# A change to a kernel

A Trainium2 kernel in raw Bass. Each change is traced through the code before it is run; then its result is given, and at the end why.

## The inputs

From the reference program:

~~~python
kernel_name = 'mk_adaln_ffn_d1_seqx_r2_1dd338'
~~~

The reference program's inputs, by name, type and shape:

~~~text
x: float32 [4, 1024, 512]
cond_512: float32 [4, 256]
L0_cond_W: float32 [1536, 512]
L0_cond_b: float32 [512]
L0_ffn_w1: float32 [2048, 512]
L0_ffn_b1: float32 [2048]
L0_ffn_w2: float32 [512, 2048]
L0_ffn_b2: float32 [512]
~~~

## The kernel

This version passes the check below. Parts that the changes do not touch are left out, as marked.

~~~python
from contextlib import ExitStack
import concourse.bass as bass
from concourse import mybir
ALU = mybir.AluOpType
ACT = mybir.ActivationFunctionType
AX = mybir.AxisListType
F32 = mybir.dt.float32
F32R = mybir.dt.float32r
BF16 = mybir.dt.bfloat16
I32 = mybir.dt.int32
I16 = mybir.dt.int16
I8 = mybir.dt.int8
U8 = mybir.dt.uint8
P = 128
TB = 512
EPS = 1e-8
LOWEST = -3.0e38
INT_EDGE = 2.0 ** 31
BANKS = 8
CONDB_AT, B1_AT = 64, 128
def adaln_quantized_ffn(nc, x, cond, cond_w, cond_b, w1, b1, w2, b2, out):
    B, S, D = x.shape
    C = cond.shape[1]
    F = w1.shape[0]
    T = B * S
    NB = T // TB
    KD = D // P
    FT = F // P
    TJ = TB // P
    KC = 2 * KD
    CK = C // P
    Q = P // 4
    SLOTS = NB // 2
    FQ = FT // 4
    WC = 4 * D
# ... lines 36 to 43 stand in the diff
    spill = nc.dram_tensor("hidden_spill", [SLOTS, P, HB], F32, kind="Internal").ap()
    with ExitStack() as ctx:
        def sb(name, shape, dt=F32, stack=ctx):
            return stack.enter_context(nc.sbuf_tensor(name, shape, dt))
        def sem(name):
            return ctx.enter_context(nc.semaphore(name))
        ident = sb("ident", [P, P])
        ident_bf = sb("ident_bf", [P, P], BF16)
        ones_col = sb("ones_col", [P, 1])
        fold = sb("fold", [P, B])
        condb_col = sb("condb_col", [P, KD])
        b1_col = sb("b1_col", [P, FT])
        xsum = sb("xsum", [P, NB * KD])
        raw_max = sb("raw_max", [P, NB * KD])
        bias1 = sb("bias1", [P, KD, B])
        bias1_inv = sb("bias1_inv", [P, KD, B])
        top1 = sb("top1", [P, B, KD])
        col = sb("col", [P, 1])
        s_in = sb("s_in", [P, 1])
        s_in_inv = sb("s_in_inv", [P, 1])
        wmax = sb("wmax", [P, 2, 4])
        winv = sb("winv", [P, 2, 4])
        sw1 = sb("sw1", [P, FT])
        sw2 = sb("sw2", [P, KD])
        s1 = sb("s1", [P, FT])
        s1_inv = sb("s1_inv", [P, FT])
        qb1 = sb("qb1", [P, FT])
        qb1_t = sb("qb1_t", [P, FT])
        qb1_i = sb("qb1_i", [P, FT], I32)
        hmax = sb("hmax", [P, FT])
        htop = sb("htop", [P, FT])
        s_h = sb("s_h", [P, 1])
        s_h_inv = sb("s_h_inv", [P, 1])
        s_quant = sb("s_quant", [P, FT])
        s2_b = sb("s2_b", [P, D])
        b2_b = sb("b2_b", [P, D])
        steps = sb("steps", [P, 2, 4, TB], I16)
        w1_t = sb("w1_t", [P, FT, KD, P], BF16)
        w2_t = sb("w2_t", [P, FT, D], BF16)
# ... lines 83 to 99 stand in the diff
        b1_rows = rows[0:FT, C + P:C + 2 * P]
        bias_in = rows[:, 0:(KD + CK) * Q].rearrange("p (k q) -> p k q", q=Q)
        act_q = pool_r[:, :].bitcast(BF16)
        x_res = pool_r
        w_in = pool_q[:, :].rearrange("p (b c) -> p b c", b=2)
        hid_q = [w1_t[:, :, :, :].rearrange("p f k q -> p f (k q)"),
                 pool_q[:, :].bitcast(BF16).rearrange("p (f t) -> p f t", t=TB)]
        bias_parts = steps[:, 0, 0:2, :].bitcast(F32).rearrange("p a b -> p (a b)")
        diag = steps[:, 1, 3, :].bitcast(F32)[:, 0:P]
        b2_tmp = steps[:, 1, 0:2, :].bitcast(F32).rearrange("p a b -> p (a b)")
# ... lines 110 to 117 stand in the diff
        rows_landed = sem("rows_landed")
        b2_landed = sem("b2_landed")
        w_landed = [sem("w_landed0"), sem("w_landed1")]
        zeroed = sem("zeroed")
        ident_ready = sem("ident_ready")
        dve_step = sem("dve_step")
        cols_turned = sem("cols_turned")
        cw_hi_ready = sem("cw_hi_ready")
        cw_lo_ready = sem("cw_lo_ready")
        x_turned = sem("x_turned")
        hi_ready = sem("hi_ready")
        lo_ready = sem("lo_ready")
        rel_done = sem("rel_done")
        rel_taken = sem("rel_taken")
        winv_ready = sem("winv_ready")
# ... lines 133 to 139 stand in the diff
        parts_ready = sem("parts_ready")
        top_ready = sem("top_ready")
        top_spread = sem("top_spread")
        last_peaked = sem("last_peaked")
        last_taken = sem("last_taken")
        s_in_ready = sem("s_in_ready")
        act_steps_ready = sem("act_steps_ready")
        first_act_ready = sem("first_act_ready")
# ... lines 148 to 150 left out
        sw2_copied = sem("sw2_copied")
# ... lines 152 to 155 left out
        xres_landed = [sem("xres_landed0"), sem("xres_landed1")]
# ... lines 157 to 160 left out
        y_done = sem("y_done")
        y_taken = sem("y_taken")
        sums_ready = sem("sums_ready")
        stored = [sem("stored0"), sem("stored1")]
        last_pieces = [(j, bank[TJ + j], slice(0, D)) for j in range(TJ - 1)]
        last_pieces += [(TJ - 1, bank[BANKS - 1], slice(0, D // 2)), (TJ - 1, bank[0], slice(D // 2, D))]
        block = ctx.enter_context(nc.Block())
# ... lines 168 to 176 stand in the diff
                if chunks is w1_chunks:
                    dst = dst.rearrange("p (j d) -> p j d", j=4)
                    src = src.rearrange("a p j d -> (a p) j d")
# ... lines 180 to 228 stand in the diff
                    sp.wait_ge(spilled[par], 16 + 16 * FQ * it)
                    for q in range(FQ):
                        sp.wait_ge(h_taken, BANKS + FT * n + 4 * (q + 1))
                        sp.dma_start(
                            spill[bass.ds(n, 1), :, q * 4 * TB:(q + 1) * 4 * TB].rearrange("a p c -> (a p) c"),
                            hidden[:, bass.ds(n * HB + q * 4 * TB, 4 * TB)]).then_inc(spilled[par], 16)
# ... lines 235 to 241 stand in the diff
                sp.wait_ge(reloaded[par], 16 + 16 * FQ * it)
                for q in range(FQ):
                    sp.wait_ge(hid_ready, 2 + FQ * n + q + 1)
                    sp.dma_start(
                        hidden[:, bass.ds(n * HB + q * 4 * TB, 4 * TB)],
                        spill[bass.ds(n, 1), :, q * 4 * TB:(q + 1) * 4 * TB].rearrange("a p c -> (a p) c")
# ... lines 248 to 255 stand in the diff
                for par in range(2):
                    n = 2 * it + par
# ... lines 258 to 272 stand in the diff
            sp.wait_ge(stored[1], 16 * (SLOTS - 1 + len(last_pieces)))
        @block.gpsimd
        def _(pool):
            pool.memset(ident[:, :], 0.0).then_inc(zeroed, 1)
            pool.memset(ident_bf[:, :], 0.0).then_inc(zeroed, 1)
            pool.wait_ge(zeroed, 2)
# ... lines 279 to 338 stand in the diff
                               start=(k < 4), stop=(k >= KC - 4))
# ... lines 340 to 346 stand in the diff
                mm = pe.matmul(XT[3][:, k * B:(k + 1) * B], bias_parts[:, k * P:(k + 1) * P], fold[:, :],
# ... lines 348 to 366 stand in the diff
            def product1(n, ft):
                pe.wait_ge(h_taken, FT * n + ft + 1)
                for k in range(KD):
                    mm = pe.matmul(bank[ft % BANKS][:, :], w1_t[:, ft, k, :],
                                   act_q[:, bass.ds(n * (KD * TB) + k * TB, TB)],
                                   start=(k == 0), stop=(k == KD - 1))
                mm.then_inc(h_done, 1)
            pe.wait_ge(h_taken, BANKS)
# ... lines 375 to 381 stand in the diff
            for k in range(1, KD):
                pe.wait_ge(first_act_ready, k + 2)
                for ft in range(BANKS):
                    mm = pe.matmul(bank[ft][:, :], w1_t[:, ft, k, :], act_q[:, k * TB:(k + 1) * TB],
                                   start=False, stop=(k == KD - 1))
                    if k == KD - 1:
                        mm.then_inc(h_done, 1)
            for ft in range(BANKS, FT):
                product1(0, ft)
            for blocks in ((1, SLOTS), (SLOTS, NB)):
                with pe.Fori(*blocks) as n:
                    pe.wait_ge(act_q_ready, 1 + n + 1)
# ... lines 394 to 400 stand in the diff
            pe.sem_inc(y_done, 1)
            def product2(n, par, tiles, first=False):
                for ft in range(FT):
                    if first and 0 < ft < 4:
                        pe.wait_ge(first_hid_ready, ft + 2)
                    elif not (first and ft == 0) and ft % 4 == 0:
                        pe.wait_ge(hid_ready, 2 + FQ * n + ft // 4 + 1)
                    for j in tiles:
                        if first and ft == 0 and j % 2 == 0:
                            pe.wait_ge(first_hid_ready, j // 2 + 1)
                        mm = pe.matmul(bank[TJ * par + j][:, :], hid_q[par][:, ft, j * P:(j + 1) * P],
                                       w2_t[:, ft, :], start=(ft == 0), stop=(ft == FT - 1))
                mm.then_inc(y_done, 1)
            for n in range(2):
                pe.wait_ge(y_taken, n + 1)
                product2(n, n, range(TJ), first=(n == 0))
            with pe.Fori(1, NB // 2 - 1) as it:
                for par in range(2):
                    pe.wait_ge(y_taken, 2 * it + par + 1)
                    product2(2 * it + par, par, range(TJ))
            pe.wait_ge(y_taken, NB - 2 + 1)
            product2(NB - 2, 0, range(TJ))
            pe.wait_ge(y_taken, NB - 1 + 1)
            for i, (j, y_bank, cols) in enumerate(last_pieces):
                if i == TJ:
                    pe.wait_ge(y_taken, NB + 1)
                for ft in range(FT):
                    if i == 0 and ft % 4 == 0:
                        pe.wait_ge(hid_ready, 2 + FQ * (NB - 1) + ft // 4 + 1)
                    mm = pe.matmul(y_bank[:, cols], hid_q[1][:, ft, j * P:(j + 1) * P], w2_t[:, ft, cols],
                                   start=(ft == 0), stop=(ft == FT - 1))
# ... lines 432 to 476 stand in the diff
                for k in range(KD):
                    ins = act.activation(act_steps[:, k * TB:(k + 1) * TB],
                                         raw[:, bass.ds((n * KD + k) * TB, TB)], ACT.Identity,
                                         scale=s_in_inv[:, 0:1], bias=bias1_inv[:, k, bass.ds(b, 1)])
                ins.then_inc(act_steps_ready, 1)
                act.wait_ge(act_steps_ready, SLOTS + 1 + n + 1)
                act.activation(act_q[:, bass.ds(n * (KD * TB), KD * TB)], act_steps, ACT.Copy
                               ).then_inc(act_q_ready, 1)
            quantize_act(1, 0)
            with act.Fori(1, B) as b:
                for par in range(2):
                    quantize_act(2 * b + par, b)
            def quantize_hidden(n, slot, q):
                act.wait_ge(hid_ready, FQ * n + q + 1)
                for f in range(4):
                    ft = 4 * q + f
                    ins = act.activation(steps[:, q % 2, f, :], hidden[:, bass.ds(slot * HB + ft * TB, TB)],
                                         ACT.Copy, scale=s_quant[:, ft:ft + 1])
                ins.then_inc(steps_ready, 1)
            act.wait_ge(s_h_ready, 1)
            act.activation(s_quant[:, :], s1[:, :], ACT.Copy, scale=s_h_inv[:, 0:1]).then_inc(s_quant_ready, 1)
            act.wait_ge(s_quant_ready, 1)
            act.sem_inc(steps_ready, 1)
# ... lines 500 to 503 left out
            with act.Fori(2, SLOTS) as slot:
                for q in range(FQ):
                    quantize_hidden(slot, slot, q)
            with act.Fori(0, SLOTS // 2) as it:
                for par in range(2):
                    slot = 2 * it + par
                    act.wait_ge(reloaded[par], 16 + 16 * FQ * (it + 1))
                    for q in range(FQ):
                        quantize_hidden(SLOTS + slot, slot, q)
        @block.vector
        def _(dve):
            done = [0]
            def step(ins):
                done[0] += 1
                ins.then_inc(dve_step, 1)
                dve.wait_ge(dve_step, done[0])
            def mark(ins):
# ... lines 521 to 610 stand in the diff
                                      ).then_inc(mean_ready, 1)
# ... lines 612 to 625 stand in the diff
                all_tops = XT[0][:, 0:P]
                step(dve.tensor_scalar(all_tops, all_tops, 1.0 / 255.0, EPS / 255.0, ALU.mult, ALU.max,
# ... lines 628 to 634 stand in the diff
            for i, (k, cols) in enumerate([(0, slice(0, HALF)), (0, slice(HALF, TB))]
                                          + [(k, slice(0, TB)) for k in range(1, KD)]):
                at = slice(k * TB + cols.start, k * TB + cols.stop)
                step(dve.tensor_scalar(steps[:, 1, k, cols], raw[:, at], bias1[:, k, 0:1],
                                       s_in_inv[:, 0:1], ALU.add, ALU.mult))
                dve.tensor_scalar(act_q[:, at], steps[:, 1, k, cols], 0.0, 255.0,
                                  ALU.max, ALU.min).then_inc(first_act_ready, 1)
                if i == 0:
                    dve.wait_ge(last_taken, 1)
                    dve.sem_inc(h_taken, BANKS)
                if i == 1:
                    dve.tensor_scalar(bias1_inv[:, :, :], bias1[:, :, :], s_in_inv[:, 0:1], None, ALU.mult
                                      ).then_inc(s_in_ready, 1)
            dve.sem_inc(act_steps_ready, 1)
            def rounded(value, as_int, kept):
                step(dve.tensor_copy(as_int, value))
                step(dve.tensor_scalar(kept, value, -INT_EDGE, INT_EDGE, ALU.max, ALU.min))
                step(dve.tensor_tensor(value, value, kept, ALU.subtract))
                step(dve.tensor_tensor(value, value, as_int, ALU.add))
            step(dve.tensor_scalar(s1[:, :], sw1[:, :], s_in[:, 0:1], None, ALU.mult))
            step(dve.reciprocal(s1_inv[:, :], s1[:, :]))
            step(dve.tensor_tensor(qb1[:, :], b1_col[:, :], s1_inv[:, :], ALU.mult))
            rounded(qb1[:, :], qb1_i[:, :], qb1_t[:, :])
            def take_h(n, slot, spill_wait):
                if spill_wait is None:
                    dve.wait_ge(act_steps_ready, 1 + SLOTS * slot)
                else:
                    dve.wait_ge(*spill_wait)
                dve.wait_ge(h_taken, BANKS + FT * n)
                for ft in range(FT):
                    dve.wait_ge(h_done, FT * n + ft + 1)
                    dve.tensor_scalar(hidden[:, bass.ds(slot * HB + ft * TB, TB)], bank[ft % BANKS][:, :],
                                      qb1[:, ft:ft + 1], hmax[:, ft:ft + 1], ALU.add, ALU.max,
                                      accum_out=hmax[:, ft:ft + 1]).then_inc(h_taken, 1)
            with dve.Fori(0, SLOTS) as slot:
                take_h(slot, slot, None)
            dve.wait_ge(b2_landed, 16)
            dve.wait_ge(sw2_copied, 1)
            step(dve.reciprocal(b2_tmp, s2_b[:, :]))
            step(dve.tensor_tensor(b2_b[:, :], b2_b[:, :], b2_tmp, ALU.mult))
            with dve.Fori(0, SLOTS // 2) as it:
                for par in range(2):
                    slot = 2 * it + par
                    take_h(SLOTS + slot, slot, (spilled[par], 16 + 16 * FQ * (it + 1)))
            dve.wait_ge(h_taken, BANKS + FT * NB)
# ... lines 680 to 682 left out
            dve.sem_inc(s_h_ready, 1)
            dve.sem_inc(hid_ready, 2)
# ... lines 685 to 691 left out
            def finish_last():
                for i, (j, y_bank, cols) in enumerate(last_pieces):
# ... lines 694 to 696 left out
                    dve.tensor_tensor(xs, xs, y, ALU.add).then_inc(y_taken, 1)
            def finish(n, par, slot, landed, casts=()):
                xs = [x_res[:, bass.ds(slot * WC + j * D, D)] for j in range(TJ)]
                ys = [bank[TJ * par + j][:, :] for j in range(TJ)]
                dve.wait_ge(xres_landed[par], landed)
                for j in range(TJ):
                    dve.tensor_tensor(xs[j], xs[j], b2_b[:, :], ALU.add).then_inc(sums_ready, 1)
                dve.wait_ge(y_done, n + 2)
                for j in range(TJ):
                    dve.tensor_tensor(ys[j], ys[j], s2_b[:, :], ALU.mult).then_inc(sums_ready, 1)
                for q in casts:
                    cast_hidden(n + 2, q, par)
                for j in range(TJ):
                    dve.wait_ge(sums_ready, 2 * TJ * n + TJ + j + 1)
                    ins = dve.tensor_tensor(xs[j], xs[j], ys[j], ALU.add)
                ins.then_inc(y_taken, 1)
            dve.sem_inc(y_taken, 1)
# ... lines 714 to 719 left out
            dve.sem_inc(hid_ready, 1)
# ... lines 721 to 725 left out
            dve.sem_inc(y_taken, 1)
# ... lines 727 to 739 left out
            dve.wait_ge(xres_landed[1], 16 * SLOTS)
# ... lines 741 to 743 left out
            dve.wait_ge(dve_step, x_summed)
# ... lines 745 to 766 left out
~~~

## The check

Each version is built for the chip and then run in the instruction-level simulator with its race detector on. The run must end, and the outputs must be finite and agree with the reference within bounds. A version can fail by a data race, a semaphore race, a deadlock, NaN or inf, wrong values, a read of memory that it has not written, or a refusal by the build. The simulator fills memory that was never written with NaN and refuses most reads of bytes that still belong to an earlier tile.

## Change 1, to the kernel above

~~~diff
--- before.py
+++ after.py
@@ -36,8 +36,14 @@
     HALF = TB // 2
     HB = FT * TB
     assert S == 2 * TB and D == TB and F == WC and NB == 2 * B == 2 * KD and NB % 4 == 0
-    x_blocks = x.rearrange("b s d -> (b s) d").rearrange("(n p j) d -> n p (j d)", p=P, j=TJ)
-    out_blocks = out.rearrange("b s d -> (b s) d").rearrange("(n p j) d -> n p (j d)", p=P, j=TJ)
+    R = 32
+    CG = P // R
+    TQ = TB // R
+    assert CG == KD
+    x_blocks = x.rearrange("b s d -> (b s) d").rearrange("(n j p) d -> n p j d", p=P, j=TJ)
+    x_squares = x.rearrange("b s d -> (b s) d").rearrange("(n q i) (c e) -> n c i q e", q=TQ, i=R, c=CG)
+    out_blocks = out.rearrange("b s d -> (b s) d").rearrange("(n j p) d -> n p j d", p=P, j=TJ)
+    cw_turned = cond_w.rearrange("(g p k) o -> g p k o", p=P, k=KD)
     cw_rows = cond_w.rearrange("(k p) o -> p k o", p=P)
     w1_chunks = w1.rearrange("(c j p) d -> c p j d", p=P, j=4)
     w2_chunks = w2.rearrange("(c p) f -> c p f", p=P)
@@ -83,17 +89,19 @@
         pool_r = sb("pool_r", [P, NB * 1024])
         pool_q = sb("pool_q", [P, 2 * WC])
         with ExitStack() as first:
-            x_in = sb("x_in", [P, 2, TJ, D], F32, first)
+            x_in = sb("x_in", [P, 2, TJ * D], F32, first)
             x_hi = sb("x_hi", [P, 2, KD, TB], F32R, first)
             x_lo = sb("x_lo", [P, 2, KD, TB], F32R, first)
             cw_hi = sb("cw_hi", [P, KD, D], F32R, first)
             cw_lo = sb("cw_lo", [P, KD, D], F32R, first)
         hidden = sb("hidden", [P, SLOTS * HB])
         raw = hidden[:, 2 * HB:4 * HB]
+        x_t = raw[:, (NB - 1) * KD * TB:NB * KD * TB].rearrange("p (k t) -> p k t", k=KD)
         cw_in = pool_r[:, 0:KD * D].rearrange("p (k o) -> p k o", k=KD)
         cw_rest = pool_r[:, KD * D:3 * KD * D].rearrange("p (k o) -> p k o", k=KC)
         w_steps = pool_r[:, 3 * KD * D:3 * KD * D + WC // 4].bitcast(I8)
-        w_bf = pool_r[:, 3 * KD * D + WC // 4:3 * KD * D + WC // 4 + WC // 2].bitcast(BF16)
+        w_bf = [pool_r[:, 3 * KD * D + WC // 4:3 * KD * D + WC // 4 + WC // 2].bitcast(BF16),
+                pool_r[:, 0:WC // 2].bitcast(BF16)]
         rows = pool_r[:, 15 * WC // 4:4 * WC]
         cond_rows = rows[0:B, 0:C].rearrange("b (k p) -> b k p", k=CK)
         condb_rows = rows[0:KD, C:C + P]
@@ -110,8 +118,8 @@
         steps_u8 = steps[:, :, :, :].bitcast(U8).rearrange("p a b t -> p (a b t)")
         bank = [ctx.enter_context(nc.psum_tensor(f"bank{i}", [P, 512], F32)) for i in range(BANKS)]
         XT = bank[0:4]
-        REL = bank[4:6]
-        x0_landed = sem("x0_landed")
+        REL = bank[4:8]
+        x0_landed = [sem(f"x0_landed{j}") for j in range(TJ)]
         x_landed = [sem("x_landed0"), sem("x_landed1")]
         cw_landed = [sem(f"cw_landed{k}") for k in range(KD)]
         rest_landed = sem("rest_landed")
@@ -133,7 +141,7 @@
         sw_ready = sem("sw_ready")
         w_steps_ready = sem("w_steps_ready")
         w_bf_ready = sem("w_bf_ready")
-        w_turned = sem("w_turned")
+        w_turned = [sem("w_turned0"), sem("w_turned1")]
         cols_taken = sem("cols_taken")
         mean_ready = sem("mean_ready")
         bias_done = sem("bias_done")
@@ -168,9 +176,9 @@
         @block.sync
         def _(sp):
             def load_x(n, par):
-                sp.dma_start(x_in[:, par, :, :].rearrange("p j d -> p (j d)"),
-                             x_blocks[bass.ds(n, 1), :, :].rearrange("a p c -> (a p) c")
-                             ).then_inc(x_landed[par], 16)
+                for c in range(CG):
+                    sp.dma_start(x_in[c * R:(c + 1) * R, par, :].rearrange("i (q e) -> i q e", q=TQ),
+                                 x_squares[n, c, :, :, :]).then_inc(x_landed[par], 16)
             def load_w(chunks, n, par):
                 dst = w_in[:, par, :]
                 src = chunks[bass.ds(n, 1)]
@@ -180,49 +188,40 @@
                 else:
                     src = src.rearrange("a p f -> (a p) f")
                 sp.dma_start(dst, src).then_inc(w_landed[par], 16)
-            def load_half(h, landed):
-                half = slice(h * TJ // 2, (h + 1) * TJ // 2)
-                sp.dma_start(x_in[:, 0, half, :].rearrange("p j d -> p (j d)"),
-                             x_blocks[0, :, half.start * D:half.stop * D]).then_inc(landed, 16)
-            def load_cw(chunks):
-                for k in chunks:
-                    sp.dma_start(cw_in[:, k, :], cw_rows[:, k, :]).then_inc(cw_landed[k], 16)
-            load_half(0, x0_landed)
-            load_cw(range(KD // 2))
-            load_half(1, x_landed[0])
-            sp.dma_start(cond_rows, cond.rearrange("b (k p) -> b k p", p=P)).then_inc(rows_landed, 16)
-            sp.dma_start(condb_rows, cond_b.rearrange("(k p) -> k p", p=P)).then_inc(rows_landed, 16)
-            sp.dma_start(b1_rows, b1.rearrange("(k p) -> k p", p=P)).then_inc(rows_landed, 16)
-            load_cw(range(KD // 2, KD))
-            load_x(1, 1)
+            for j in range(TJ):
+                sp.dma_start(x_in[:, 0, j * D:(j + 1) * D], x_blocks[0, :, j, :]).then_inc(x0_landed[j], 16)
+            sp.dma_start(x_in[:, 1, :].rearrange("p (j d) -> p j d", d=D), x_blocks[1]).then_inc(x_landed[1], 16)
             load_w(w1_chunks, 0, 0)
-            load_w(w1_chunks, 1, 1)
             for par in range(2):
                 sp.sem_inc(spilled[par], 16)
                 sp.sem_inc(reloaded[par], 16)
             def turn_w(n):
-                sp.wait_ge(w_bf_ready, 1 + n + 1)
+                sp.wait_ge(w_bf_ready, n + 1)
                 if n < KD:
                     dst = w1_t[:, 4 * n:4 * n + 4, :, :].rearrange("p f k q -> p (f k) q")
                 else:
                     dst = w2_t[:, :, (n - KD) * P:(n - KD + 1) * P]
-                sp.dma_start_transpose(dst, w_bf).then_inc(w_turned, 16)
-            for n in range(2):
-                sp.wait_ge(x_turned, KD * (n + 1))
-                load_x(n + 2, n)
-                sp.wait_ge(w_steps_ready, 4 * (n + 1))
-                load_w(w1_chunks, n + 2, n)
-                if n == 1:
-                    sp.dma_start(cw_rest, cw_rows[:, KD:3 * KD, :]).then_inc(rest_landed, 16)
+                sp.dma_start_transpose(dst, w_bf[n % 2]).then_inc(w_turned[n % 2], 16)
+            sp.wait_ge(x_turned, KD)
+            load_x(2, 0)
+            load_w(w1_chunks, 1, 1)
+            for n in range(NB):
+                if n + 3 < NB:
+                    sp.wait_ge(x_turned, KD * (n + 2))
+                    load_x(n + 3, (n + 1) % 2)
+                if n + 2 < NB:
+                    sp.wait_ge(w_steps_ready, 4 * (n + 1))
+                    if n + 2 < KD:
+                        load_w(w1_chunks, n + 2, n % 2)
+                    else:
+                        load_w(w2_chunks, n + 2 - KD, n % 2)
+                turn_w(n)
+                if n == 2:
+                    sp.dma_start(cw_rest[:, 0:KD, :], cw_turned[1]).then_inc(rest_landed, 16)
+                if n == 3:
+                    sp.dma_start(cw_rest[:, KD:KC, :], cw_rows[:, 2 * KD:3 * KD, :]).then_inc(rest_landed, 16)
+                if n == 5:
                     sp.dma_start(b2_b[:, :], b2.partition_broadcast(P)).then_inc(b2_landed, 16)
-                turn_w(n)
-            for n in range(2, NB):
-                if n + 2 < NB:
-                    sp.wait_ge(x_turned, KD * (n + 1))
-                    load_x(n + 2, n % 2)
-                    sp.wait_ge(w_steps_ready, 4 * (n + 1))
-                    load_w(w2_chunks, n - 2, n % 2)
-                turn_w(n)
             with sp.Fori(0, SLOTS // 2) as it:
                 for par in range(2):
                     n = 2 * it + par
@@ -235,7 +234,8 @@
             for i in range(SLOTS):
                 sp.wait_ge(h_done, FT * (2 * i + 2))
                 sp.wait_ge(xres_landed[i % 2], 16 * (i // 2))
-                sp.dma_start(x_res[:, i * WC:(i + 1) * WC], x_blocks[i + SLOTS]).then_inc(xres_landed[i % 2], 16)
+                sp.dma_start(x_res[:, i * WC:(i + 1) * WC].rearrange("p (j d) -> p j d", d=D), x_blocks[i + SLOTS]
+                             ).then_inc(xres_landed[i % 2], 16)
             for par in range(2):
                 sp.wait_ge(spilled[par], 16 + 16 * FQ * SLOTS // 2)
             def reload(n, it, par):
@@ -248,8 +248,9 @@
                     ).then_inc(reloaded[par], 16)
             def store(n, slot, blk, par):
                 sp.wait_ge(y_taken, 2 + n + 1)
-                sp.dma_start(out_blocks[bass.ds(blk, 1), :, :].rearrange("a p c -> (a p) c"),
-                             x_res[:, bass.ds(slot * WC, WC)]).then_inc(stored[par], 16)
+                sp.dma_start(out_blocks[bass.ds(blk, 1), :, :, :].rearrange("a p j d -> (a p) j d"),
+                             x_res[:, bass.ds(slot * WC, WC)].rearrange("p (j d) -> p j d", d=D)
+                             ).then_inc(stored[par], 16)
             with sp.Fori(0, SLOTS // 2) as it:
                 for par in range(2):
                     reload(2 * it + par, it, par)
@@ -258,15 +259,15 @@
                     store(n, n, n + SLOTS, par)
                     sp.wait_ge(stored[par], 16 * (it + 1))
                     sp.wait_ge(xres_landed[par], 16 * (SLOTS // 2 + it))
-                    sp.dma_start(x_res[:, bass.ds(n * WC, WC)],
-                                 x_blocks[bass.ds(n, 1), :, :].rearrange("a p c -> (a p) c")
+                    sp.dma_start(x_res[:, bass.ds(n * WC, WC)].rearrange("p (j d) -> p j d", d=D),
+                                 x_blocks[bass.ds(n, 1), :, :, :].rearrange("a p j d -> (a p) j d")
                                  ).then_inc(xres_landed[par], 16)
             for n in range(SLOTS - 1):
                 store(n + SLOTS, n, n, n % 2)
             n = SLOTS - 1
             for i, (j, _, cols) in enumerate(last_pieces):
                 sp.wait_ge(y_taken, 2 + NB - 1 + i + 1)
-                sp.dma_start(out_blocks[n, :, j * D + cols.start:j * D + cols.stop],
+                sp.dma_start(out_blocks[n, :, j, cols],
                              x_res[:, n * WC + j * D + cols.start:n * WC + j * D + cols.stop]
                              ).then_inc(stored[1], 16)
             sp.wait_ge(stored[0], 16 * SLOTS)
@@ -279,60 +280,81 @@
             for m in (ident, ident_bf):
                 pool.affine_select(out=m[:, :], in_=m[:, :], compare_op=ALU.not_equal, fill=1.0, base=0,
                                    pattern=[[-1, P]], channel_multiplier=1).then_inc(ident_ready, 1)
+            for n in range(2, NB):
+                for k in range(KD):
+                    pool.wait_ge(hi_ready, KD * n + k + 1)
+                    pool.tensor_tensor(x_lo[:, n % 2, k, :], x_t[:, k, :], x_hi[:, n % 2, k, :].bitcast(F32),
+                                       ALU.subtract).then_inc(lo_ready, 1)
         @block.tensor
         def _(pe):
             pe.wait_ge(ident_ready, 2)
             def keep_warm(products, moving, free_bank):
                 for _ in range(products):
                     pe.matmul(free_bank[:, 0:moving.shape[-1]], ident_bf[:, :], moving, start=True, stop=True)
-            def turn_x(n, it, par):
-                pe.wait_ge(x_landed[par], 16 * (it + 1))
-                for k in range(KD):
-                    pe.wait_ge(lo_ready, KD * (n - 1) + k + 1)
-                    for j in range(TJ):
-                        mm = pe.transpose(XT[k][:, j * P:(j + 1) * P], x_in[:, par, j, k * P:(k + 1) * P],
-                                          ident[:, :])
-                    mm.then_inc(x_turned, 1)
-            def relation(n, par, ot):
-                pe.wait_ge(rel_taken, KD * n + ot + 1)
+            def turned_by_pe(n, j, k):
+                return pe.transpose(XT[k][:, j * P:(j + 1) * P],
+                                    x_in[:, n, j * D:(j + 1) * D].rearrange("p (r k) -> p k r", k=KD)[:, k, :],
+                                    ident[:, :])
+            def product(n, k, ot, w, v):
+                return pe.matmul(REL[ot][:, :], w[:, k, ot * P:(ot + 1) * P], v[:, n % 2, k, :],
+                                 start=(k == 0 and w is cw_hi and v is x_hi),
+                                 stop=(k == KD - 1 and w is cw_lo))
+            def relation(n, ot):
+                pe.wait_ge(rel_taken, KD * (n - 1) + ot + 1)
                 for k in range(KD):
                     if ot == 0:
                         pe.wait_ge(lo_ready, KD * n + k + 1)
-                        pe.wait_ge(cw_lo_ready, k + 1)
-                    for m, (w, v) in enumerate(((cw_hi, x_hi), (cw_hi, x_lo), (cw_lo, x_hi))):
-                        mm = pe.matmul(REL[ot % 2][:, :], w[:, k, ot * P:(ot + 1) * P], v[:, par, k, :],
-                                       start=(k == 0 and m == 0), stop=(k == KD - 1 and m == 2))
+                    for w, v in ((cw_hi, x_hi), (cw_hi, x_lo), (cw_lo, x_hi)):
+                        mm = product(n, k, ot, w, v)
                 mm.then_inc(rel_done, 1)
-            for h, landed in enumerate((x0_landed, x_landed[0])):
-                keep_warm((20, 9)[h], ident_bf[:, :], REL[0])
-                pe.wait_ge(landed, 16)
+            keep_warm(26, ident_bf[:, :], REL[0])
+            for j in range(TJ):
+                pe.wait_ge(x0_landed[j], 16)
                 for k in range(KD):
-                    for j in range(h * TJ // 2, (h + 1) * TJ // 2):
-                        mm = pe.transpose(XT[k][:, j * P:(j + 1) * P], x_in[:, 0, j, k * P:(k + 1) * P],
-                                          ident[:, :])
-                    if h == 1:
+                    mm = turned_by_pe(0, j, k)
+                    if j == TJ - 1:
                         mm.then_inc(x_turned, 1)
+                keep_warm(3, ident_bf[:, :], REL[1])
+            for k in range(KD - 1):
+                pe.wait_ge(cw_hi_ready, k + 1)
+                pe.wait_ge(hi_ready, k + 1)
+                for ot in range(KD):
+                    product(0, k, ot, cw_hi, x_hi)
+                pe.wait_ge(cw_lo_ready, k + 1)
+                for ot in range(KD):
+                    product(0, k, ot, cw_lo, x_hi)
+                pe.wait_ge(lo_ready, k + 1)
+                for ot in range(KD):
+                    product(0, k, ot, cw_hi, x_lo)
             pe.wait_ge(rows_landed, 48)
-            turned = bank[7]
+            turned = bank[0]
             for k in range(CK):
                 pe.transpose(turned[:, k * B:(k + 1) * B], cond_rows[:, k, :], ident[0:B, 0:B])
             pe.transpose(turned[:, CONDB_AT:CONDB_AT + KD], condb_rows, ident[0:KD, 0:KD])
             pe.transpose(turned[:, B1_AT:B1_AT + FT], b1_rows, ident[0:FT, 0:FT]).then_inc(cols_turned, 1)
-            with pe.Fori(0, NB // 2 - 1) as it:
-                for par in range(2):
-                    n = 2 * it + par
-                    relation(n, par, 0)
-                    turn_x(n + 1, it + par, 1 - par)
-                    for ot in range(1, KD):
-                        relation(n, par, ot)
-            n = NB - 2
-            relation(n, 0, 0)
-            turn_x(n + 1, NB // 2 - 1, 1)
-            for ot in range(1, KD):
-                relation(n, 0, ot)
+            k = KD - 1
+            pe.wait_ge(cw_hi_ready, KD)
+            pe.wait_ge(hi_ready, KD)
+            for ot in range(KD):
+                product(0, k, ot, cw_hi, x_hi)
+            pe.wait_ge(lo_ready, KD)
+            pe.wait_ge(cw_lo_ready, KD)
+            for ot in range(KD):
+                product(0, k, ot, cw_hi, x_lo)
+                product(0, k, ot, cw_lo, x_hi).then_inc(rel_done, 1)
+                if ot == 0:
+                    pe.wait_ge(x_landed[1], 16)
+                    pe.wait_ge(cols_taken, 1)
+                    for kk in range(KD):
+                        for j in range(TJ):
+                            mm = turned_by_pe(1, j, kk)
+                        mm.then_inc(x_turned, 1)
+            for n in range(1, NB - 1):
+                for ot in range(KD):
+                    relation(n, ot)
             pe.wait_ge(mean_ready, 2)
             pe.wait_ge(lo_ready, KD * (NB - 1) + 1)
-            pe.wait_ge(rest_landed, 16)
+            pe.wait_ge(rest_landed, 32)
             for k in range(KC):
                 v = bias_in[:, k if k < KD else KD + (k - KD) % CK, :]
                 mm = pe.matmul(XT[0][(k % 4) * Q:(k % 4 + 1) * Q, :], v, cw_rest[:, k, :],
@@ -340,7 +362,7 @@
             mm.then_inc(bias_done, 1)
             n = NB - 1
             for ot in range(2):
-                relation(n, 1, ot)
+                relation(n, ot)
             pe.wait_ge(lo_ready, KD * NB)
             pe.wait_ge(parts_ready, 1)
             for k in range(KD):
@@ -348,19 +370,20 @@
                                start=True, stop=True)
             mm.then_inc(bias_done, 1)
             for ot in range(2, KD):
-                relation(n, 1, ot)
+                relation(n, ot)
             def spread_top(count):
                 pe.wait_ge(top_ready, count)
                 pe.matmul(XT[0][:, 0:P], ones_col[:, 0:1].to_broadcast([P, P]), diag, start=True, stop=True
                           ).then_inc(top_spread, 1)
             warm_w1 = w1_t[:, 0, :, :].rearrange("p k q -> p (k q)")
-            pe.wait_ge(cols_taken, 1)
-            pe.wait_ge(w_turned, 16 * KD)
+            pe.wait_ge(rel_taken, NB * KD - 1)
+            for par in range(2):
+                pe.wait_ge(w_turned[par], 16 * KD // 2)
             keep_warm(4, warm_w1, bank[6])
             spread_top(1)
             pe.wait_ge(sw_ready, NB)
             for k in range(KD):
-                mm = pe.matmul(bank[BANKS - 1][:, k * P:(k + 1) * P], sw2[:, k:k + 1].to_broadcast([P, P]),
+                mm = pe.matmul(bank[3][:, k * P:(k + 1) * P], sw2[:, k:k + 1].to_broadcast([P, P]),
                                ident[:, :], start=True, stop=True)
             mm.then_inc(sw2_spread, 1)
             keep_warm(1, warm_w1, bank[6])
@@ -375,7 +398,7 @@
             for h in range(2):
                 pe.wait_ge(first_act_ready, h + 1)
                 for ft in range(BANKS):
-                    if h == 0 and ft == BANKS - 1:
+                    if h == 0 and ft == 3:
                         pe.wait_ge(sw2_copied, 1)
                     pe.matmul(bank[ft][:, h * HALF:(h + 1) * HALF], w1_t[:, ft, 0, :],
                               act_q[:, h * HALF:(h + 1) * HALF], start=(h == 0), stop=False)
@@ -394,7 +417,8 @@
                     for ft in range(FT):
                         product1(n, ft)
             pe.wait_ge(h_taken, FT * (NB - 1) + BANKS + 11)
-            pe.wait_ge(w_turned, 16 * NB)
+            for par in range(2):
+                pe.wait_ge(w_turned[par], 16 * NB // 2)
             keep_warm(6, w2_t[:, 0, :], bank[2])
             spread_top(2)
             keep_warm(5, w2_t[:, 0, :], bank[2])
@@ -432,45 +456,47 @@
                 mm.then_inc(y_done, 1)
         @block.scalar
         def _(act):
-            def take_hi(n, par, chunks=range(KD)):
-                for k in chunks:
-                    act.wait_ge(x_turned, KD * n + k + 1)
-                    act.activation(x_hi[:, par, k, :], XT[k][:, :], ACT.Copy,
-                                   accum_out=xsum[:, bass.ds(n * KD + k, 1)]).then_inc(hi_ready, 1)
-            def quantize_w(n, par, w2_rows):
+            def take_hi(n, k):
+                act.wait_ge(x_turned, KD * n + k + 1)
+                act.activation(x_hi[:, n % 2, k, :], XT[k][:, :] if n < 2 else x_t[:, k, :],
+                               ACT.Copy, accum_out=xsum[:, n * KD + k:n * KD + k + 1]).then_inc(hi_ready, 1)
+            def quantize_w(n, w2_rows):
                 act.wait_ge(winv_ready, n + 1)
-                act.wait_ge(w_bf_ready, 1 + n)
+                act.wait_ge(w_bf_ready, n)
                 for j in range(4):
-                    s = 0 if w2_rows else j
-                    act.activation(w_steps[:, j * D:(j + 1) * D], w_in[:, par, j * D:(j + 1) * D], ACT.Copy,
-                                   scale=winv[:, par, s:s + 1]).then_inc(w_steps_ready, 1)
+                    t = 0 if w2_rows else j
+                    act.activation(w_steps[:, j * D:(j + 1) * D], w_in[:, n % 2, j * D:(j + 1) * D], ACT.Copy,
+                                   scale=winv[:, n % 2, t:t + 1]).then_inc(w_steps_ready, 1)
+                act.wait_ge(w_steps_ready, 4 * (n + 1))
+                if n >= 2:
+                    act.wait_ge(w_turned[n % 2], 16 * (n // 2))
+                if n == 1:
+                    act.wait_ge(cw_lo_ready, KD)
+                act.activation(w_bf[n % 2], w_steps, ACT.Copy).then_inc(w_bf_ready, 1)
             act.sem_inc(act_q_ready, 2)
             act.sem_inc(act_steps_ready, SLOTS + 1)
-            def take_cw(k):
+            for k in range(KD):
+                act.dma_start(cw_in[:, k, :], cw_turned[0, :, k, :]).then_inc(cw_landed[k], 16)
+            act.dma_start(cond_rows, cond.rearrange("b (k p) -> b k p", p=P)).then_inc(rows_landed, 16)
+            act.dma_start(condb_rows, cond_b.rearrange("(k p) -> k p", p=P)).then_inc(rows_landed, 16)
+            act.dma_start(b1_rows, b1.rearrange("(k p) -> k p", p=P)).then_inc(rows_landed, 16)
+            for k in range(KD):
                 act.wait_ge(cw_landed[k], 16)
                 act.activation(cw_hi[:, k, :], cw_in[:, k, :], ACT.Copy).then_inc(cw_hi_ready, 1)
-            for k in range(KD // 2):
-                take_cw(k)
-            take_hi(0, 0, range(KD // 2))
-            for k in range(KD // 2, KD):
-                take_cw(k)
-                take_hi(0, 0, [k])
-            with act.Fori(0, KD // 2) as it:
-                for par in range(2):
-                    n = 2 * it + par
-                    take_hi(n + 1, 1 - par)
-                    quantize_w(n, par, False)
-            for n in range(KD, NB):
+                take_hi(0, k)
+            for n in range(NB):
                 if n + 1 < NB:
-                    take_hi(n + 1, (n + 1) % 2)
-                quantize_w(n, n % 2, True)
+                    for k in range(KD):
+                        take_hi(n + 1, k)
+                quantize_w(n, n >= KD)
             act.wait_ge(last_peaked, 1)
-            act.activation(raw[:, (NB * KD - 1) * TB:NB * KD * TB], REL[1][:, :], ACT.Copy).then_inc(last_taken, 1)
+            act.activation(raw[:, (NB * KD - 1) * TB:NB * KD * TB], REL[KD - 1][:, :], ACT.Copy).then_inc(last_taken, 1)
             act.wait_ge(sw2_spread, 1)
-            act.activation(s2_b[:, :], bank[BANKS - 1][:, :], ACT.Copy).then_inc(sw2_copied, 1)
+            act.activation(s2_b[:, :], bank[3][:, :], ACT.Copy).then_inc(sw2_copied, 1)
             act.wait_ge(last_taken, 1)
             act.wait_ge(s_in_ready, 1)
-            act.wait_ge(w_turned, 16 * NB)
+            for par in range(2):
+                act.wait_ge(w_turned[par], 16 * NB // 2)
             act_steps = steps_u8[:, 0:KD * TB]
             def quantize_act(n, b):
                 act.wait_ge(act_q_ready, 1 + n)
@@ -521,90 +547,64 @@
                 done[0] += 1
                 ins.then_inc(dve_step, 1)
                 return done[0]
-            def take_lo(n, par, chunks=range(KD)):
-                for k in chunks:
-                    dve.wait_ge(hi_ready, KD * n + k + 1)
-                    dve.tensor_tensor(x_lo[:, par, k, :], XT[k][:, :], x_hi[:, par, k, :].bitcast(F32),
-                                      ALU.subtract).then_inc(lo_ready, 1)
+            def take_lo(n, k):
+                dve.wait_ge(hi_ready, KD * n + k + 1)
+                dve.tensor_tensor(x_lo[:, n, k, :], XT[k][:, :], x_hi[:, n, k, :].bitcast(F32),
+                                  ALU.subtract).then_inc(lo_ready, 1)
+            def turn_x(n):
+                dve.wait_ge(x_landed[n % 2], 16 * (CG * (n // 2) + n % 2))
+                dve.wait_ge(rel_done, KD * (n - 1))
+                squares = x_in[:, n % 2, :].rearrange("p (q r k) -> p k q r", q=TQ, k=KD)
+                for k in range(KD):
+                    if n > 2:
+                        dve.wait_ge(lo_ready, KD * (n - 1) + k + 1)
+                    dve.transpose(x_t[:, k, :].rearrange("p (q i) -> p q i", i=R),
+                                  squares[:, k, :, :]).then_inc(x_turned, 1)
             def take_relation(n, ot):
                 dve.wait_ge(rel_done, KD * n + ot + 1)
-                dve.tensor_scalar(raw[:, bass.ds((n * KD + ot) * TB, TB)], REL[ot % 2][:, :], 1.0, None,
-                                  ALU.mult, ALU.max, accum_out=raw_max[:, bass.ds(n * KD + ot, 1)]
+                dve.tensor_scalar(raw[:, (n * KD + ot) * TB:(n * KD + ot + 1) * TB], REL[ot][:, :], 1.0, None,
+                                  ALU.mult, ALU.max, accum_out=raw_max[:, n * KD + ot:n * KD + ot + 1]
                                   ).then_inc(rel_taken, 1)
-            def scale_w(n, it, par, w2_rows):
-                base = done[0] + 2 * n
+            def scale_w(n, w2_rows):
                 cols = 1 if w2_rows else 4
-                dve.wait_ge(w_landed[par], 16 * (it + 1))
-                dve.tensor_reduce(wmax[:, par, 0:cols], w_in[:, par, :].rearrange("p (j d) -> p j d", j=cols),
-                                  AX.X, ALU.max, apply_absolute_value=True).then_inc(dve_step, 1)
-                dve.wait_ge(dve_step, base + 1)
-                dve.tensor_scalar(wmax[:, par, 0:cols], wmax[:, par, 0:cols], EPS, 1.0 / 127.0, ALU.max, ALU.mult
-                                  ).then_inc(dve_step, 1)
-                dve.wait_ge(dve_step, base + 2)
-                dve.tensor_copy(sw2[:, bass.ds(n - KD, 1)] if w2_rows else sw1[:, bass.ds(4 * n, 4)],
+                par = n % 2
+                dve.wait_ge(w_landed[par], 16 * (n // 2 + 1))
+                step(dve.tensor_reduce(wmax[:, par, 0:cols], w_in[:, par, :].rearrange("p (j d) -> p j d", j=cols),
+                                       AX.X, ALU.max, apply_absolute_value=True))
+                step(dve.tensor_scalar(wmax[:, par, 0:cols], wmax[:, par, 0:cols], EPS, 1.0 / 127.0,
+                                       ALU.max, ALU.mult))
+                dve.tensor_copy(sw2[:, n - KD:n - KD + 1] if w2_rows else sw1[:, 4 * n:4 * n + 4],
                                 wmax[:, par, 0:cols]).then_inc(sw_ready, 1)
                 dve.reciprocal(winv[:, par, 0:cols], wmax[:, par, 0:cols]).then_inc(winv_ready, 1)
-            def cast_w(n):
-                dve.wait_ge(w_steps_ready, 4 * (n + 1))
-                dve.wait_ge(w_turned, 16 * n)
-                dve.tensor_copy(w_bf, w_steps).then_inc(w_bf_ready, 1)
             step(dve.memset(ones_col[:, :], 1.0))
             step(dve.memset(hmax[:, :], LOWEST))
             step(dve.memset(raw_max[:, :], LOWEST))
-            dve.sem_inc(rel_taken, 2)
-            dve.sem_inc(w_bf_ready, 1)
-            def take_cw_lo(k):
+            for k in range(KD):
                 dve.wait_ge(cw_landed[k], 16)
                 dve.wait_ge(cw_hi_ready, k + 1)
                 dve.tensor_tensor(cw_lo[:, k, :], cw_in[:, k, :], cw_hi[:, k, :].bitcast(F32), ALU.subtract
                                   ).then_inc(cw_lo_ready, 1)
-            for k in range(KD // 2):
-                take_cw_lo(k)
-            take_lo(0, 0, range(KD // 2))
-            for k in range(KD // 2, KD):
-                take_cw_lo(k)
-                take_lo(0, 0, [k])
+                take_lo(0, k)
             dve.wait_ge(ident_ready, 1)
             step(dve.tensor_reduce(fold[:, :], ident[:, :].rearrange("p (g q) -> p q g", q=Q)[:, 0:B, :],
                                    AX.X, ALU.add))
             dve.wait_ge(cols_turned, 1)
             step(dve.memset(rows[:, 0:(KD + CK) * Q], 0.0))
             step(dve.tensor_copy(bias_in[:, KD:KD + CK, 0:B],
-                                 bank[7][:, 0:CK * B].rearrange("p (k b) -> p k b", k=CK)))
-            step(dve.tensor_copy(condb_col[:, :], bank[7][:, CONDB_AT:CONDB_AT + KD]))
-            dve.tensor_copy(b1_col[:, :], bank[7][:, B1_AT:B1_AT + FT]).then_inc(cols_taken, 1)
-            def phase1_block(n, it, par, w2_rows, last, means=False):
-                if last:
-                    scale_w(n, it, par, w2_rows)
-                    dve.wait_ge(bias_done, 1)
-                    dve.tensor_copy(bias_parts, XT[0][:, :]).then_inc(parts_ready, 1)
-                    take_relation(n, 0)
-                else:
-                    take_relation(n, 0)
-                    scale_w(n, it, par, w2_rows)
-                    take_lo(n + 1, 1 - par, range(KD - 1))
-                take_relation(n, 1)
-                if not last:
-                    take_lo(n + 1, 1 - par, [KD - 1])
-                if last:
-                    cast_w(n)
-                    done[0] += 2 * NB
-                    dve.wait_ge(bias_done, 2)
-                    for k in range(KD):
-                        ins = dve.tensor_scalar(bias1[:, k, :], XT[3][:, k * B:(k + 1) * B],
-                                                condb_col[:, k:k + 1], None, ALU.add)
-                    step(ins)
-                take_relation(n, 2)
-                if not last:
-                    cast_w(n)
-                if last:
-                    dve.wait_ge(rel_taken, 2 + NB * KD - 1)
-                    step(dve.tensor_tensor(top1[:, :, :], by_batch[:, 0], by_batch[:, 1], ALU.max))
-                    step(dve.tensor_tensor(top1[:, :, :], top1[:, :, :],
-                                           bias1[:, :, :].rearrange("p k b -> p b k"), ALU.add))
-                    step(dve.tensor_reduce(col[:, :], top1[:, :, :], AX.XY, ALU.max))
-                    return
-                elif means:
+                                 bank[0][:, 0:CK * B].rearrange("p (k b) -> p k b", k=CK)))
+            step(dve.tensor_copy(condb_col[:, :], bank[0][:, CONDB_AT:CONDB_AT + KD]))
+            dve.tensor_copy(b1_col[:, :], bank[0][:, B1_AT:B1_AT + FT]).then_inc(cols_taken, 1)
+            for ot in range(KD):
+                take_relation(0, ot)
+                take_lo(1, ot)
+            for n in range(1, NB - 1):
+                turn_x(n + 1)
+                if n == 1:
+                    scale_w(0, False)
+                for ot in range(KD - 1):
+                    take_relation(n, ot)
+                scale_w(n, n >= KD)
+                if n == NB - 2:
                     halves = xsum[:, :].rearrange("p (b h k) -> p h k b", h=2, k=KD)
                     dve.wait_ge(hi_ready, NB * KD)
                     dve.tensor_tensor(bias_in[:, 0:KD, 0:B], halves[:, 0], halves[:, 1], ALU.add
@@ -612,14 +612,25 @@
                     dve.wait_ge(mean_ready, 1)
                     dve.tensor_scalar(bias_in[:, 0:KD, 0:B], bias_in[:, 0:KD, 0:B], 1.0 / S, None, ALU.mult
                                       ).then_inc(mean_ready, 1)
-                take_relation(n, 3)
+                take_relation(n, KD - 1)
             by_batch = raw_max[:, :].rearrange("p (b h k) -> p h b k", h=2, k=KD)
-            with dve.Fori(0, KD // 2) as it:
-                for par in range(2):
-                    phase1_block(2 * it + par, it, par, False, False)
-            for n in range(KD, NB - 1):
-                phase1_block(n, n // 2, n % 2, True, False, means=(n == NB - 2))
-            phase1_block(NB - 1, NB // 2 - 1, 1, True, True)
+            n = NB - 1
+            scale_w(n, True)
+            dve.wait_ge(bias_done, 1)
+            dve.tensor_copy(bias_parts, XT[0][:, :]).then_inc(parts_ready, 1)
+            take_relation(n, 0)
+            take_relation(n, 1)
+            dve.wait_ge(bias_done, 2)
+            for k in range(KD):
+                ins = dve.tensor_scalar(bias1[:, k, :], XT[3][:, k * B:(k + 1) * B],
+                                        condb_col[:, k:k + 1], None, ALU.add)
+            step(ins)
+            take_relation(n, 2)
+            dve.wait_ge(rel_taken, NB * KD - 1)
+            step(dve.tensor_tensor(top1[:, :, :], by_batch[:, 0], by_batch[:, 1], ALU.max))
+            step(dve.tensor_tensor(top1[:, :, :], top1[:, :, :],
+                                   bias1[:, :, :].rearrange("p k b -> p b k"), ALU.add))
+            step(dve.tensor_reduce(col[:, :], top1[:, :, :], AX.XY, ALU.max))
             def scale_of(count, scale, inverse):
                 dve.tensor_scalar(diag, ident[:, :], col[:, 0:1], None, ALU.mult).then_inc(top_ready, 1)
                 dve.wait_ge(top_spread, count)
@@ -628,7 +639,7 @@
                                        accum_out=scale[:, :]))
                 step(dve.reciprocal(inverse[:, :], scale[:, :]))
             dve.wait_ge(rel_done, NB * KD)
-            dve.tensor_scalar(bias_parts, REL[1][:, :], bias1[:, KD - 1, B - 1:B], col[:, 0:1],
+            dve.tensor_scalar(bias_parts, REL[KD - 1][:, :], bias1[:, KD - 1, B - 1:B], col[:, 0:1],
                               ALU.add, ALU.max, accum_out=col[:, :]).then_inc(last_peaked, 1)
             dve.wait_ge(last_peaked, 1)
             scale_of(1, s_in, s_in_inv)
~~~

### Trace

Step 1, hunks in order.
- Layout: `x_blocks`, `out_blocks` become token = 512n+128j+p; `x_squares` and `cw_turned` are new.
- Buffers: `x_in` is flattened; `x_t` is raw block 7; `w_bf` becomes two buffers, the second being `pool_r[:, 0:WC // 2]`.
- PSUM and semaphores: `REL` is banks 4 to 7; `x0_landed` is four semaphores; `w_turned` is two.
- SP: squares loads, a new load order, `turn_w` over two buffers, `rest_landed` 32; residual and store patterns are 3-D.
- Pool: x_lo for blocks 2 to 7.
- PE: PE transposes for blocks 0 and 1 only; `turned` in bank 0; interleaved block 0; sw2 spread in bank 3; waits on both `w_turned`.
- ACT: loads cond_w and the rows, takes over the w_bf cast, copies from REL[3].
- DVE: `turn_x` with 32x32 transposes, unrolled phase 1, `cast_w` removed, REL[3] for the last peak.

Step 2, sizes. From the assert and the slices: D=TB=512, KD=4, NB=8, FT=16, WC=2048, SLOTS=4, HB=8192. The first-stack buffers take 4096·3+2048·2 = 16384 floats. They underlie hidden[0:16384] if the freed space is handed to `hidden`. raw begins at 16384, so x_t is clear of x_hi and x_lo.

Step 3, do the layouts agree? The PE transpose takes features 4r+k. `cw_turned[0]` row (p,k) is 4p+k, which matches. For squares, partition 32c+i at column 128q+e holds token 32q+i, feature 128c+e, with e=4r+k. The Trainium skill says the DVE transposes each 32x32 block independently, so x_t[32c+r, k, 32q+i] is feature 4(32c+r)+k of token 32q+i. That matches. The mean uses `cw_turned[1]`, while the cond rows stay in (k p) order with `cw_rows`. Output bank j, partition p is token 128j+p, equal to x_res and out_blocks.

Step 4, x loads. x_landed[0] reaches 64 after block 2, and `turn_x(2)` waits 16·4=64. x_landed[1] is 16 after block 1 and 80 after block 3; the wait is 16·(4+1)=80. Block 4 is loaded only after x_turned 12, that is, after turn_x(2) passed its wait. The last, block 7, waits 16·(12+1)=208 = 16+3·64. The counts agree, and each slot is refilled only after its transposes.

Step 5, is x_hi overwritten early? ACT `take_hi(2,0)` waits x_turned 9, incremented by DVE after `rel_done` ≥ 4, so PE has finished block 0. Pool follows hi_ready 9. x_t reuse: turn_x(3), k waits lo_ready 8+k+1, which is Pool's read after ACT's. For block 7, `take_relation(7,0)` writes x_t after rel_done 29, and relation(7,0) waited lo_ready up to 32. All are closed by these waits. lo_ready passes from DVE (8 increments) to Pool only through hi_ready 9, behind turn_x(2) on the FIFO DVE.

Step 6, PSUM. `turned` overwrites bank 0 after lo_ready 3, so XT[0] has been read. Block 1 transposes wait `cols_taken` and lo_ready 4. relation(1,0) waits rel_taken 1, the read of bank 4; relation(n,ot) waits 4(n-1)+ot+1 in general. start is set once per bank, and stop lands on cw_lo at k=3, which is last in both orders. sw2 in bank 3 follows top_ready, after DVE read XT[3] for bias1; the main product waits sw2_copied at ft==3. Bank 7 is read by DVE, then by ACT after last_peaked, then written after h_taken 8, which follows last_taken.

Step 7, progress. DVE: cols_taken, relation 0 with lo 1, turn_x(2), scale_w(0), relation 1 for ot 0 to 2, scale_w(1), relation 1 for ot 3. SP needs x_turned 8, w_steps_ready 4, w_bf_ready 1, in that order. ACT supplies the last two after winv_ready 1 and take_hi(1). scale_w(2) waits w_landed[0] 32, loaded after w_steps_ready 4, which needs winv_ready 1 from n=1. For n=5, x_turned 28 comes from turn_x(6), before scale_w(5). No cycle appears.

Step 8, the w buffers in phase 1. w_steps is int8 at floats 6144 to 6656, w_bf[0] at 6656 to 7680, rows from 7680. w_bf[1] is floats 0 to 1024, under cw_in; the cast for n=1 waits cw_lo_ready 4. Casts n≥2 wait `w_turned[n % 2]` ≥ 16(n//2), so n=7 waits 48, the transpose of block 5. Inside phase 1 both buffers are guarded. All transposes stay on the SP stream, so the two-stream corruption does not arise.

Step 9, who next writes floats 0 to 1024? `act_q = pool_r[:, :].bitcast(BF16)`; block 0 is bf16 0 to 2048, exactly floats 0 to 1024. DVE writes it in the first-act loop: `dve.tensor_scalar(act_q[:, at], ...)`. Is that ordered behind cast 7 (`act.activation(w_bf[n % 2], ...)`) and behind `sp.dma_start_transpose(dst, w_bf[n % 2])` for n=7?
- DVE waits before i=0: rel_done 32, last_peaked (its own), top_spread 1, steps on dve_step. The file lines between `scale_of(1, ...)` and the loop are contiguous.
- top_spread 1 comes from PE, after rel_taken 31 and `w_turned[par]` ≥ 16·4//2 = 32. That covers transposes 1 and 3 of buffer 1, not 5 or 7.
- rel_done 32 implies hi_ready 32. take_hi(7,·) stands in ACT's n=6 iteration before quantize_w(6), so it proves only casts up to 5.
- `dve.wait_ge(last_taken, 1)` comes after the i=0 write. It covers ACT's cast 7 for i≥1, but not SP's DMA, which is issued after w_bf_ready 8.
- The waits for 64 are on ACT before quantize_act, behind s_in_ready given at i=1, and on PE much later. Neither holds DVE.
So DVE's write of bf16 columns 0 to 255 is unordered against ACT's write of the same bytes. The writes of columns 0 to 2047 are unordered against the DMA's read.

Step 10, did the single buffer share this? The old w_bf stood at floats 6656 to 7680, in act_q blocks 6 and 7, which ACT writes after its full w_turned wait. The move of the second buffer to 0 creates the overlap.

Step 11, remaining places. rest_landed 32 matches two DMAs. The final w_turned waits of 64 match four transposes each. xres and out patterns keep their increments. Nothing there fails.

Step 12, weighing. The layout change and the phase-1 handshakes hold. The only fault found is pool_r floats 0 to 1024: w_bf[1] of block 7 against act_q block 0, with no increment joining SP's last transpose to DVE. The forecast is a data race there. Wrong w2 weights would follow only on a schedule where the overlap actually bites.

Verdict before the run: it fails with a data race (chance of passing: 6 in 100).

### Result

The version failed with a data race.

~~~text
RaceCondition: Single-core race (core 0)
WRITE(pool_r) without proper synchronization with prior op READ(pool_r) that updates w_turned1 to 64, but this WRITE only waited on w_turned1 >= 32. The prior op is SDMA packets on HWDGE queue of SP (qSPDynamicHW) engines 0,1,2,3,4,5,6,7,8,9,10,11,12,13,14,15 (#47 on engine 0).
Prior Instruction I-123 :  SP DmaTransposeAnt wait:S[w_bf_ready]>=8 out=[dt.bfloat16@w2_t_set+384:[[8192, 128], [512, 16], [1, 128]]] in=[dt.bfloat16@pool_r_set:[[16384, 128], [1, 2048]]] tile_src_rows=16 tile_src_cols=128  update:S[w_turned1]+=16
Current Instruction I-2985 : DVE TensorScalarPtr wait:S[dve_step]>=30 out=[dt.bfloat16@pool_r_set:[[16384, 128], [1, 256]]] in=[dt.int16@steps_set+2048:[[4096, 128], [1, 256]], 0, 255] op0=AluOpType.max reverse0=False op1=AluOpType.min reverse1=False apply_transpose=False is_tensor_scalar_addr=False is_scalar_tensor_tensor=False is_tensor_tensor_scan=False negate_second_output=False  update:S[first_act_ready]++1
  F
~~~

## Trying a fix

Step 9 found this fault. I-123 is SP's transpose for n=7, reading `w_bf[1]` and raising `w_turned1` to 64; I-2985 is the first `act_q` write, columns 0 to 255, known only behind 32. DVE needs its own wait for 64 before that loop.

~~~diff
--- before.py
+++ after.py
@@ -644,4 +644,5 @@
             dve.wait_ge(last_peaked, 1)
             scale_of(1, s_in, s_in_inv)
+            dve.wait_ge(w_turned[1], 16 * NB // 2)
             for i, (k, cols) in enumerate([(0, slice(0, HALF)), (0, slice(HALF, TB))]
                                           + [(k, slice(0, TB)) for k in range(1, KD)]):
~~~

The count 64 needs all four transposes of buffer 1, so it orders their reads, and through `w_bf_ready` 8 also cast 7, before every `act_q` write of block 0. A deadlock is the new risk: SP's last transpose needs cast 7, which needs `winv_ready` 8 from `scale_w(7)`, already passed on DVE, and `w_turned1` 48. None waits for the first act. A second hidden fault remains possible. Chance of passing: 88 in 100.

The patched version passed the check.

The pass confirms that the wait for 64 on `w_turned[1]` closes the reported race without a deadlock; the patched version was not run on a chip. The patch cures the fault and keeps the whole change. It gives up the overlap of DVE's first-act loop with the last transposes of buffer 1. Raising PE's wait on `w_turned[1]` before `spread_top(1)` to 64 could also serve, untried: DVE waits on `top_spread`, so a wait of its own is not the only way.

## Why change 1 failed

The deciding rule comes from the message: a write must be ordered behind the DMA read of its bytes. The Trainium skill's DMA page gives the chip side: the full completion increment is the ordering available. Before the change, ACT's wait on the full transpose count kept its later `act_q` writes off the single buffer.

A chip could be harmed too: if DVE came first, the transpose would put activation values in `w2_t`, or the late cast would overwrite `act_q` (not run).

The trace in hindsight. The trace's forecast was right, by the real cause. Step 9 decided it by listing the waits ahead of DVE's first `act_q` write and finding only 32 of 64. The race that step 9 also names, between ACT's cast 7 and DVE's first write, is not in the message; the same wait closes it, since the last transpose is issued after that cast. The pass of the patched version shows no fault of layout, PSUM reuse or progress in the simulator. Step 2 rests on an assumption, and says so: that the freed space is handed to `hidden`.

To carry over. When a scratch buffer is placed in memory that a later phase reuses, find the later writers of those bytes, and check that each is ordered, by its engine's own waits or through another engine's, behind the last DMA that reads the buffer, not only behind an earlier one.
